# Expert-phase up-projection handshake between TensorE and ScalarE, and the register form of the spaced semaphore waits

A Trainium2 kernel in raw Bass, reviewed for correctness before it was run.

## The reference

~~~python
import numpy as np
import jax
import jax.numpy as jnp
def _softmax(x, axis=-1):
    return jax.nn.softmax(x, axis=axis)
def _gelu(x):
    return jax.nn.gelu(x, approximate=True)
def _silu(x):
    return jax.nn.silu(x)
def _sigmoid(x):
    return jax.nn.sigmoid(x)
def _layernorm(x, axis=-1, eps=1e-05):
    m = jnp.mean(x, axis=axis, keepdims=True)
    v = jnp.var(x, axis=axis, keepdims=True)
    return (x - m) / jnp.sqrt(v + eps)
def _scatter_add(tgt, idx, src, axis=0):
    return tgt.at[idx].add(src)
def _segment_sum(src, seg, n):
    return jax.ops.segment_sum(src, seg, n)
kernel_name = 'mk_xattn_ffn_d1_seqx_r4_0c28ee'
def setup_inputs(seed: int=0):
    np.random.seed(seed)
    _w = jnp.asarray
    def _rec_inputs():
        import jax
        import jax.numpy as jnp
        _rk = jax.random.key(seed)
        x = -0.0002928 + 1 * jax.random.normal(jax.random.fold_in(_rk, 1), (8, 256, 256), jnp.float32)
        _lenS = 256 - jax.random.randint(jax.random.fold_in(_rk, 7), (8,), 0, max(1, 256 // 4) + 1, jnp.int32)
        _lenS2 = 256 - jax.random.randint(jax.random.fold_in(_rk, 8), (8,), 0, max(1, 256 // 4) + 1, jnp.int32)
        _ctx_1024P = jax.random.normal(jax.random.fold_in(_rk, 11), (8, 16, 256), jnp.float32)
        _ctx_1024c = jax.random.dirichlet(jax.random.fold_in(_rk, 511), 0.3 * jnp.ones((16,), jnp.float32), (8, 256))
        _ctx_1024t = jnp.einsum('bsk,bkd->bsd', _ctx_1024c, _ctx_1024P)
        _ctx_1024t = _ctx_1024t * jax.lax.rsqrt(jnp.mean(jnp.square(_ctx_1024t)) + 1e-12) * 0.953939
        ctx_1024 = -1.39393e-06 + 0.999914 * (_ctx_1024t + 0.3 * jax.random.normal(jax.random.fold_in(_rk, 611), (8, 256, 256), jnp.float32))
        return (x, ctx_1024)
    x, ctx_1024 = _rec_inputs()
    def _L0_xattn_setup():
        import jax, jax.numpy as jnp
        import numpy as np
        DIM = 256
        NUM_HEADS = 16
        HEAD_DIM = DIM // NUM_HEADS
        key = jax.random.key(seed)
        ks = jax.random.split(key, 11)
        B, N, C = (2, 512, DIM)
        s = 1.0 / np.sqrt(C)
        inp = {'q': jax.random.normal(ks[0], (B, N, C), jnp.float32), 'k': jax.random.normal(ks[1], (B, N, C), jnp.float32), 'v': jax.random.normal(ks[2], (B, N, C), jnp.float32), 'Wq': jax.random.normal(ks[3], (C, C), jnp.float32) * s, 'bq': jnp.zeros((C,), jnp.float32), 'Wk': jax.random.normal(ks[4], (C, C), jnp.float32) * s, 'bk': jnp.zeros((C,), jnp.float32), 'Wv': jax.random.normal(ks[5], (C, C), jnp.float32) * s, 'bv': jnp.zeros((C,), jnp.float32), 'Wo': jax.random.normal(ks[6], (C, C), jnp.float32) * s, 'bo': jnp.zeros((C,), jnp.float32)}
        return inp
    _L0_xattn_all = _L0_xattn_setup()
    _L0_xattn_in = {k: v for k, v in _L0_xattn_all.items() if k in ('Wq', 'bq', 'Wk', 'bk', 'Wv', 'bv', 'Wo', 'bo')}
    del _L0_xattn_all
    def _L0_ffn_setup():
        import jax, jax.numpy as jnp
        import numpy as np
        B, S, H, M, E, K = (4, 512, 256, 1024, 8, 2)
        key = jax.random.key(seed)
        ks = jax.random.split(key, 6)
        x = jax.random.normal(ks[0], (B, S, H), dtype=jnp.float32)
        Wr = jax.random.normal(ks[1], (E, H), dtype=jnp.float32) * (1.0 / np.sqrt(H))
        W1 = jax.random.normal(ks[2], (E, M, H), dtype=jnp.float32) * np.sqrt(2.0 / (H + M))
        b1 = jax.random.normal(ks[3], (E, M), dtype=jnp.float32) * 1e-06
        W2 = jax.random.normal(ks[4], (E, H, M), dtype=jnp.float32) * np.sqrt(2.0 / (H + M))
        b2 = jax.random.normal(ks[5], (E, H), dtype=jnp.float32) * 1e-06
        return {'x': x, 'Wr': Wr, 'W1': W1, 'b1': b1, 'W2': W2, 'b2': b2}
    _L0_ffn_all = _L0_ffn_setup()
    _L0_ffn_in = {k: v for k, v in _L0_ffn_all.items() if k in ('Wr', 'W1', 'b1', 'W2', 'b2')}
    del _L0_ffn_all
    return {'x': x, 'ctx_1024': ctx_1024, 'L0_xattn_Wq': _L0_xattn_in['Wq'], 'L0_xattn_bq': _L0_xattn_in['bq'], 'L0_xattn_Wk': _L0_xattn_in['Wk'], 'L0_xattn_bk': _L0_xattn_in['bk'], 'L0_xattn_Wv': _L0_xattn_in['Wv'], 'L0_xattn_bv': _L0_xattn_in['bv'], 'L0_xattn_Wo': _L0_xattn_in['Wo'], 'L0_xattn_bo': _L0_xattn_in['bo'], 'L0_ffn_Wr': _L0_ffn_in['Wr'], 'L0_ffn_W1': _L0_ffn_in['W1'], 'L0_ffn_b1': _L0_ffn_in['b1'], 'L0_ffn_W2': _L0_ffn_in['W2'], 'L0_ffn_b2': _L0_ffn_in['b2']}
def reference(x, ctx_1024, L0_xattn_Wq, L0_xattn_bq, L0_xattn_Wk, L0_xattn_bk, L0_xattn_Wv, L0_xattn_bv, L0_xattn_Wo, L0_xattn_bo, L0_ffn_Wr, L0_ffn_W1, L0_ffn_b1, L0_ffn_W2, L0_ffn_b2):
    import jax
    import jax.numpy as jnp
    def _L0_xattn_ref(q, k, v, Wq, bq, Wk, bk, Wv, bv, Wo, bo):
        import jax, jax.numpy as jnp
        import numpy as np
        DIM = 256
        NUM_HEADS = 16
        HEAD_DIM = DIM // NUM_HEADS
        B, Nq, C = q.shape
        Nkv = k.shape[1]
        H, D = (NUM_HEADS, HEAD_DIM)
        qh = (q @ Wq.T + bq).reshape(B, Nq, H, D).transpose(0, 2, 1, 3)
        kh = (k @ Wk.T + bk).reshape(B, Nkv, H, D).transpose(0, 2, 1, 3)
        vh = (v @ Wv.T + bv).reshape(B, Nkv, H, D).transpose(0, 2, 1, 3)
        scale = D ** (-0.5)
        attn = jax.nn.softmax(jnp.einsum('bhqd,bhkd->bhqk', qh, kh) * scale, axis=-1)
        out = jnp.einsum('bhqk,bhkd->bhqd', attn, vh)
        out = out.transpose(0, 2, 1, 3).reshape(B, Nq, C)
        return out @ Wo.T + bo
    def _L0_ffn_ref(x, Wr, W1, b1, W2, b2):
        import jax, jax.numpy as jnp
        import numpy as np
        B, S, H, M, E, K = (4, 512, 256, 1024, 8, 2)
        logits = jnp.einsum('bsh,eh->bse', x, Wr)
        probs = jax.nn.softmax(logits, axis=-1)
        top_v, top_i = jax.lax.top_k(probs, K)
        top_v = top_v / jnp.sum(top_v, axis=-1, keepdims=True)
        out = jnp.zeros_like(x)
        for e in range(E):
            w_e = jnp.sum(jnp.where(top_i == e, top_v, 0.0), axis=-1)
            h = jnp.einsum('bsh,mh->bsm', x, W1[e]) + b1[e]
            h = jax.nn.gelu(h, approximate=False)
            y = jnp.einsum('bsm,hm->bsh', h, W2[e]) + b2[e]
            out = out + y * w_e[..., None]
        return out
    x = x + _L0_xattn_ref(_layernorm(x, axis=-1), ctx_1024, ctx_1024, L0_xattn_Wq, L0_xattn_bq, L0_xattn_Wk, L0_xattn_bk, L0_xattn_Wv, L0_xattn_bv, L0_xattn_Wo, L0_xattn_bo)
    x = x + _L0_ffn_ref(_layernorm(x, axis=-1), L0_ffn_Wr, L0_ffn_W1, L0_ffn_b1, L0_ffn_W2, L0_ffn_b2)
    return x
_drawn_inputs = setup_inputs
def setup_inputs(seed=0):
    import zlib
    import numpy as np
    out = dict(_drawn_inputs(seed))
    spreads = {'L0_xattn_bq': (0.0, 0.1),
     'L0_xattn_bk': (0.0, 0.1),
     'L0_xattn_bv': (0.0, 0.1),
     'L0_xattn_bo': (0.0, 0.1)}
    factors = {}
    for name, (base, spread) in spreads.items():
        noise = np.random.default_rng([zlib.crc32(name.encode()), seed]).standard_normal(out[name].shape)
        drawn = base * np.exp(spread * noise) if base else spread * noise
        out[name] = jnp.asarray(drawn.astype(out[name].dtype))
    for name, factor in factors.items():
        out[name] = (out[name] * factor).astype(out[name].dtype)
    return out
~~~

## The kernel before

This version failed with a data race:

~~~text
PsumBankConflict: PSUM bank conflict (core 0): Activation READ(bank0) and the earlier PE WRITE(bank0) both use PSUM bank 0, partitions 0-31, and nothing orders them: the earlier instruction is PE instruction #2467 and engine Activation is only synchronized with PE instructions through #2458. Two engines may not access one 2048-byte PSUM bank within the same 32-partition quadrant at the same time, reads included and whether or not their bytes overlap (here partitions 0-127 on PE and 0-127 on Activation): the bank is one single-ported RAM per partition and the hardware does not arbitrate. On trn2 the NEFF runs to completion and NRT reports TRAINIUM_NC_ERROR_TYPE_PSUM_COLLISION (NRT_EXEC_COMPLETED_WITH_ERR, code 1004), a colliding read can return corrupted data and a colliding Activation or DVE write is mostly dropped; measured for every pairing of a PE write, an Activation read or write and a DVE read or write in one block, clean across quadrants and across banks. Order the two with a semaphore wait, or put them on different banks. (neuron-cc's scheduler fences such pairs, in a pass concourse does not run; Tile serializes the accesses to each PSUM bank.)
Prior Instruction I-3634 :  PE Matmult out=[dt.float32@bank0_set+256:[[512, 128], [1, 128]]] in=[dt.float16@area_set+5184:[[20480, 128], [1, 128]], dt.float16@expert_weights_set:R[PE_tmp_3632][[65536, 128], [1, 128]]] start_tensor_calc=False stop_tensor_calc=False tile_size=(128, 128) tile_position=(0, 0) 
[cut]
~~~

Parts that the change does not touch are left out, as marked.

~~~python
import concourse.bass as bass
from concourse import mybir
from contextlib import ExitStack
B, N, C = 8, 256, 256
H = 16
D = C // H
E, M = 8, 1024
P = 128
KC = C // P
JT = N // P
MC = M // P
TOK = B * N
PAIRS = TOK * 2
NT = PAIRS // P + E - 1
REG = TOK + P
HR = 64
R3 = 3 * D
VW = D + 2
OW = D + 1
ROW = 272
R_ID, R_W = C, C + 1
EPS = 1e-5
XS, WS, HS = 1024.0, 512.0, 8.0
EW = 2 * 2 * KC * M
EH = EW // 2
CH = 1024
NCH = EH // CH
PRE = 6
LAG_ST, LAG_PV = 2, 4
SLOTS = H + LAG_PV
STEPS = B + 3
def cross_attention_moe(nc, x, ctxT, wqT, wkT, wvT, woT, bqk, bv, bo, wrT, w12, b1, b2, out):
    fp32, fp16, bf16 = mybir.dt.float32, mybir.dt.float16, mybir.dt.bfloat16
    i32, u32 = mybir.dt.int32, mybir.dt.uint32
    ALU, ACT, X = mybir.AluOpType, mybir.ActivationFunctionType, mybir.AxisListType.X
    ds = bass.ds
    q_st = nc.dram_tensor("q_stacked", (B, H, HR, N), fp16, kind="Internal").ap()
    k_st = nc.dram_tensor("k_stacked", (B, H, HR, N), fp16, kind="Internal").ap()
    routed = nc.dram_tensor("routed_rows", (E * REG + P, ROW), fp32, kind="Internal").ap()
    acc = nc.dram_tensor("accumulated", (TOK + P, C), fp32, kind="Internal").ap()
    with ExitStack() as ctx:
        def sb(name, shape, dt=fp32):
            return ctx.enter_context(nc.sbuf_tensor(name, shape, dt))
        Wx = sb("expert_weights", [P, E, EW], fp16)
        spare = Wx[:, PRE:E, :].rearrange("p e w -> p (e w)")
        NQ = 3 * H * N
        NV = 3 * JT * H * VW
# ... lines 48 to 50 left out
        AREA = 10240
# ... lines 52 to 61 left out
        Pe = a(4 * JT * N).rearrange("p (r j n) -> p r j n", r=4, j=JT)
        Pl = a(4 * JT * N // 2).bitcast(fp16).rearrange("p (r j n) -> p r j n", r=4, j=JT)
        ctx_T = a(KC * N).rearrange("p (k n) -> p k n", k=KC)
        xnT = a(KC * N).rearrange("p (k n) -> p k n", k=KC)
        qk32 = a(KC * N).rearrange("p (k n) -> p k n", k=KC)
        k16 = a(KC * N).bitcast(fp16).rearrange("p (s k n) -> p s k n", s=2, k=KC)
        q16 = a(KC * N).bitcast(fp16).rearrange("p (s k n) -> p s k n", s=2, k=KC)
        VAT = a.at
        v32 = a(JT * C).rearrange("p (j c) -> p j c", j=JT)
        o_n = a(JT * C).rearrange("p (j c) -> p j c", j=JT)
        oT = a(KC * N).rearrange("p (k n) -> p k n", k=KC)
        used = a.at
        f = Carve()
        b2_bc = f(E * C).rearrange("p (e c) -> p e c", e=E)
        xr = f(2 * C).rearrange("p (r c) -> p r c", r=2)
        meta = f(2 * 16).rearrange("p (r c) -> p r c", r=2)
        xT = f(2 * 2 * KC * P // 2).bitcast(fp16).rearrange("p (r s n) -> p r s n", r=2, s=2 * KC)
        h32 = f(2 * M).rearrange("p (r m n) -> p r m n", r=2, m=MC)
        hh = f(M).bitcast(fp16).rearrange("p (r m n) -> p r m n", r=2, m=MC)
        hl = f(M).bitcast(fp16).rearrange("p (r m n) -> p r m n", r=2, m=MC)
        y = f(3 * C).rearrange("p (r c) -> p r c", r=3)
        assert f.at <= VAT and used <= AREA
        x_in = sb("x_in", [P, JT, C])
        xn = sb("x_normed", [P, JT, C])
        x_res = sb("x_residual", [P, JT, C])
        x1 = sb("x_attended", [P, JT, C])
        xn2 = sb("x_attended_normed", [P, JT, C])
        rows = sb("rows", [P, JT, ROW])
        rows16 = rows[:, :, :].bitcast(fp16)
        pad = sb("pad_row", [P, ROW])
        xt2 = sb("x_attended_T", [P, JT, 2 * KC, P], fp16)
        wq, wk, wv, wo = (sb(n, [P, KC, C]) for n in ("wq", "wk", "wv", "wo"))
        stage = sb("weights_in", [P, 2, CH])
        bqk_s = sb("bias_qk", [P, 2 * KC])
        bv_bc, bo_bc = sb("bias_v", [P, C]), sb("bias_o", [P, C])
        b1_s = sb("bias_1", [P, E * MC])
        wr32 = sb("router_in", [P, KC, E])
        wr = sb("router", [P, 2, KC, E], fp16)
        id32, id16 = sb("ident32", [P, P]), sb("ident16", [P, P], fp16)
        tri, ones = sb("strict_tri", [P, P], bf16), sb("ones", [P, P], bf16)
        tok = sb("token", [P, TOK // P], i32)
        expert_no = sb("expert_no", [P, E])
        region = sb("region_start", [P, E])
        base = sb("next_row", [P, E])
        mx = sb("maxima", [P, 2 * JT * (H // 2)])
        mrow = sb("minus_max_rows", [2 * JT * (H // 2), P], fp16)
        minus_half = sb("minus_half", [P, JT])
        stats = sb("stats", [P, JT, 6])
        mv = sb("mean_var", [P, JT, 2])
        rstd = sb("rstd", [P, JT])
        stats2 = sb("stats2", [P, JT, 6])
        mv2 = sb("mean_var2", [P, JT, 2])
        rstd2 = sb("rstd2", [P, JT])
        rsum = sb("one_by_sum", [P, JT, 4])
        lg = sb("logits", [P, JT, E])
        top = sb("top_logits", [P, JT, 8])
        topi = sb("top_index", [P, JT, 8], u32)
        topf = sb("top_index_f", [P, JT, 2])
        hot = sb("one_hot", [P, JT, 2, E])
        both = sb("both_hot", [P, JT, E], bf16)
        gap = sb("logit_gap", [P, JT])
        eg = sb("exp_gap", [P, JT])
        den = sb("denominator", [P, JT])
        wt = sb("pair_weight", [P, JT, 2])
        hw = sb("hot_weight", [P, JT, 2, E])
        pos8 = sb("rank_row", [P, JT, E])
        hp = sb("hot_row", [P, JT, 2, E])
        posf = sb("pair_row_f", [P, JT * 2])
        pos = sb("pair_row", [P, JT * 2], u32)
        tn, tni = sb("tiles_f", [1, E]), sb("tiles_i", [1, 2, E], i32)
        tcum = sb("tiles_cum", [1, E])
        one8 = sb("one8", [1, E])
        tix = sb("tile_no", [1, NT])
        tle, tlx = (area[0:1, VAT + i * NT * E:VAT + (i + 1) * NT * E].rearrange("p (t e) -> p t e", e=E)
                    for i in range(2))
        tex, trow = sb("tile_expert_f", [1, NT]), sb("tile_row_f", [1, NT])
        tskip = sb("tile_skip", [1, NT])
        te_i, tr_i = sb("tile_expert", [1, NT], i32), sb("tile_row", [1, NT], i32)
        pad_at = sb("pad_start", [1, E], i32)
        bank = [ctx.enter_context(nc.psum_tensor(f"bank{i}", [P, 512], fp32)) for i in range(8)]
        S_b = [bank[i][:, :].rearrange("p (j n) -> p j n", j=JT) for i in (0, 1)]
        T_b = [bank[i][:, :].rearrange("p (j n) -> p j n", j=JT) for i in (2, 3)]
        O_b = [bank[i][:, 0:JT * 4 * OW].rearrange("p (j h d) -> p j h d", j=JT, h=4) for i in (4, 5)]
        J_b = [bank[6], bank[7]]
        sems = {}
        def sem(name):
            if name not in sems:
                sems[name] = ctx.enter_context(nc.semaphore(name))
            return sems[name]
        def wait(eng, name, value):
            if isinstance(value, int) and value <= 0:
                return
            eng.wait_ge(sem(name), value)
        def wait_apart(eng, name, value):
            if not isinstance(value, int):
                value = eng.compute_val(value)
                eng.wait_ge(sem("iotas"), 4)
            wait(eng, name, value)
        uses = [("k", 0, 0), ("v", 1, 0), ("oT", 0, 3), ("xT", 1, 0), ("q", 0, 0), ("x1", 1, 3), ("rowT", 0, 3),
                ("logit", 1, 3), ("rank", 0, 3), ("maxT", 1, 1)]
        def bank_of(name):
            return next(b for n, b, _ in uses if n == name)
        def wait_bank(eng, name, t, static):
            at = next(i for i, u in enumerate(uses) if u[0] == name)
            step, i = 0, at
            while True:
                i -= 1
                if i < 0:
                    i, step = len(uses) - 1, step + 1
                n, b, stage = uses[i]
                if static and t - step < 0:
                    return
                if b == uses[at][1] and (not static or 0 <= t - step - stage < B):
                    wait(eng, n + "_read", t - step - stage + 1)
                    return
        class Chain:
            def __init__(self, name, per):
                self.name, self.per, self.k = name, per, 0
            def did(self, ins):
                self.k += 1
                ins.then_inc(sem(self.name), 1)
            def wait(self, eng, b, apart=False):
                (wait_apart if apart else wait)(eng, self.name, self.per * b + self.k)
            def close(self):
                assert self.k == self.per, (self.name, self.k)
                self.k = 0
        def stages(t, static):
            return [t - s if not static or 0 <= t - s < B else None for s in range(4)]
        def pipeline(eng, step):
            for t in range(4):
                step(t, True)
            with eng.Fori(4, B) as t:
                step(t, False)
            for t in range(B, STEPS):
                step(t, True)
        def expert_of(t, static):
            return t - 2 if not static or 0 <= t - 2 < PRE else None
        block = ctx.enter_context(nc.Block())
        @block.sync
        def _(sp):
            def load(dst, src, name):
                sp.dma_start(dst, src).then_inc(sem(name), 16)
            def load_x(b):
                load(x_in[:, :, :], x[ds(b * N, N), :].rearrange("(j p) c -> p j c", p=P), "x_in")
            def load_ctx(b):
                load(ctx_T, ctxT[ds(b, 1), :, :].rearrange("b (k p) n -> p (b k) n", p=P), "ctx_in")
            load_x(0)
            load_ctx(0)
            load(wk[:, :, :], wkT.rearrange("(k p) c -> p k c", p=P), "wk_in")
            load(bqk_s[:, :], bqk, "bqk_in")
            load(wv[:, :, :], wvT.rearrange("(k p) c -> p k c", p=P), "wv_in")
            load(bv_bc[:, :], bv.partition_broadcast(P), "bv_in")
            load(wq[:, :, :], wqT.rearrange("(k p) c -> p k c", p=P), "wq_in")
            load(wo[:, :, :], woT.rearrange("(k p) c -> p k c", p=P), "wo_in")
            load(bo_bc[:, :], bo.partition_broadcast(P), "bo_in")
            load(wr32[:, :, :], wrT.rearrange("(k p) e -> p k e", p=P), "wr_in")
            load(b1_s[:, :], b1, "b1_in")
            wait_apart(sp, "pad_made", 2)
            load(q_st[:, :, R3, :].rearrange("b h n -> (b h) n"), pad[:, 0:N // 2].bitcast(fp16), "q_zero_out")
            load(routed[E * REG:E * REG + P, :], pad[:, :], "pad_out")
            load(acc[TOK:TOK + P, :], pad[:, 0:C], "acc_pad_out")
            def load_weights(e, c):
                n = NCH * e + c
                wait_apart(sp, "w_high", n - 1)
                wait_apart(sp, "w_low", n - 1)
                load(stage[:, c % 2, :], w12[ds(e, 1), :, c * CH:(c + 1) * CH].rearrange("e p w -> (e p) w"),
                     f"w_in{c % 2}")
            def step(t, static):
                b_a, b_s, b_c, b_d = stages(t, static)
                e = expert_of(t, static)
                if b_a is not None and (not static or b_a > 0):
                    wait_apart(sp, "xn_done", 2 * b_a)
                    load_x(b_a)
                    wait_apart(sp, "v_mm", b_a)
                    load_ctx(b_a)
                if e is not None:
                    load_weights(e, 0)
                    load_weights(e, 1)
                if b_d is not None:
                    wait_apart(sp, "x1_read", b_d)
                    load(x_res[:, :, :], x[ds(b_d * N, N), :].rearrange("(j p) c -> p j c", p=P), "x_res_in")
                if b_a is not None:
                    wait_apart(sp, "k_split", b_a + 1)
                    for r, part in enumerate((0, 1, 0)):
                        for c in range(KC):
                            load(k_st[ds(b_a, 1), c * 8:c * 8 + 8, r * D:(r + 1) * D, :].rearrange(
                                "b h d n -> (b h) d n"), k16[:, part, c, :], "k_out")
                    wait_apart(sp, "k_out", 96 * (b_a + 1))
                    wait_apart(sp, "k_back", 16 * b_a)
                    wait_apart(sp, "st_mm", H * (b_a - 2))
                    wait_apart(sp, "qkv_const", 4)
# ... lines 253 to 308 left out
        def _(pe):
# ... lines 310 to 362 left out
                    for j in range(JT):
                        last = nc.tensor.transpose(ps[:, k, j * P:(j + 1) * P], src[:, j, k * P:(k + 1) * P], id32[:, :])
                last.then_inc(sem(name + "_mm"), 1)
            def step(t, static):
                b_a, b_s, b_c, b_d = stages(t, static)
                for i in range(SLOTS):
                    if b_a is not None:
                        if i == 0:
                            wait(pe, "ctx_in", 16 * (b_a + 1))
                            wait(pe, "wk_in", 16)
                            project_T("k", wk, ctx_T, b_a, t, static)
                        if i == 1:
                            wait(pe, "wv_in", 16)
                            project("v", wv, ctx_T, t, static)
                    if b_d is not None and i == 2:
                        wait(pe, "o_read", 4 * (b_d + 1))
                        transposed("oT", o_n, t, static)
                    if b_a is not None:
                        if i == 3:
                            wait(pe, "xn_done", 2 * (b_a + 1))
                            wait(pe, "consts", 4)
                            transposed("xT", xn, t, static)
                        if i == 5:
                            wait(pe, "xT_read", b_a + 1)
                            wait(pe, "wq_in", 16)
                            project_T("q", wq, xnT, b_a, t, static)
                    if b_d is not None:
                        if i == 6:
                            wait(pe, "oT_read", b_d + 1)
                            wait(pe, "wo_in", 16)
                            project("x1", wo, oT, t, static)
                        if i == 10:
                            wait_bank(pe, "rowT", t, static)
                            wait(pe, "row_parts", b_d + 1)
                            ps = J_b[bank_of("rowT")][:, :].bitcast(fp16).rearrange("p (j s n) -> p j s n", j=JT, s=4)
                            for j in range(JT):
                                for s in range(2 * KC):
                                    last = nc.tensor.transpose(ps[:, j, s, :], rows16[:, j, s * P:(s + 1) * P], id16[:, :])
                            last.then_inc(sem("rowT_mm"), 1)
                        if i == 12:
                            wait_bank(pe, "logit", t, static)
                            wait(pe, "rowT_read", b_d + 1)
                            wait(pe, "router_split", 2)
                            for j in range(JT):
                                ps = J_b[bank_of("logit")][:, j * E:(j + 1) * E]
                                for k in range(KC):
                                    mm(ps, xt2[:, j, k, :], wr[:, 0, k, :], start=k == 0, stop=False)
                                    mm(ps, xt2[:, j, k, :], wr[:, 1, k, :], start=False, stop=False)
                                    last = mm(ps, xt2[:, j, KC + k, :], wr[:, 0, k, :], start=False, stop=k == KC - 1)
                            last.then_inc(sem("logit_mm"), 1)
                        if i == 15:
                            wait_bank(pe, "rank", t, static)
                            wait(pe, "both_hot", b_d + 1)
                            ps = J_b[bank_of("rank")]
                            mm(ps[:, 0:E], tri[:, :], both[:, 0, :], start=True, stop=True)
                            mm(ps[:, E:2 * E], tri[:, :], both[:, 1, :], start=True, stop=False)
                            mm(ps[:, E:2 * E], ones[:, :], both[:, 0, :], start=False, stop=True)
                            mm(ps[:, 2 * E:3 * E], ones[:, :], both[:, 0, :], start=True, stop=False)
                            mm(ps[:, 2 * E:3 * E], ones[:, :], both[:, 1, :], start=False, stop=True).then_inc(
                                sem("rank_mm"), 1)
                    if b_s is not None:
                        if i < H:
                            attend_scores(b_s, i)
                        if i == H + 2:
                            wait_bank(pe, "maxT", t, static)
                            wait(pe, "max_done", H * (b_s + 1))
                            nc.tensor.transpose(J_b[bank_of("maxT")][0:32, 0:P], mx[:, :], id32[:, :]).then_inc(
                                sem("maxT_mm"), 1)
                    if b_c is not None:
                        if LAG_ST <= i < H + LAG_ST:
                            attend_scores_T(b_c, i - LAG_ST)
                        if i >= LAG_PV:
                            attend_values(b_c, i - LAG_PV)
            pipeline(pe, step)
            def tile_T(t, p):
                wait(pe, "rows_in", 16 * (t + 1))
                wait(pe, "tile_T_read", t)
                ps = bank[6][:, 0:2 * P].bitcast(fp16).rearrange("p (s n) -> p s n", s=2 * KC)
                src = xr[:, p, :].bitcast(fp16)
                for s in range(2 * KC):
                    last = nc.tensor.transpose(ps[:, s, :], src[:, s * P:(s + 1) * P], id16[:, :])
                last.then_inc(sem("tile_T_mm"), 1)
            def up(t, p):
                e = pe.value_load(te_i[0:1, ds(t, 1)], min_val=0, max_val=E - 1)
                wait(pe, "tile_T_read", t + 1)
                for m in range(MC):
                    if m % 4 == 0:
                        wait(pe, "gelu_done", MC * (t - 2) + m + 4)
                    ps = bank[2 * p + m // 4][:, (m % 4) * P:(m % 4 + 1) * P]
                    for k in range(KC):
                        at = k * M + m * P
                        hi, lo = Wx[:, ds(e, 1), at:at + P], Wx[:, ds(e, 1), EH + at:EH + at + P]
                        mm(ps, hi, xT[:, p, k, :], start=k == 0, stop=False)
                        mm(ps, hi, xT[:, p, KC + k, :], start=False, stop=False)
                        last = mm(ps, lo, xT[:, p, k, :], start=False, stop=k == KC - 1)
                    last.then_inc(sem("up_mm"), 1)
            def down(t, p):
                e = pe.value_load(te_i[0:1, ds(t, 1)], min_val=0, max_val=E - 1)
                wait(pe, "y_read", t - 1)
                ps = bank[4 + p][:, 0:C]
                for m in range(MC):
                    if m % 4 == 0:
                        wait(pe, "h_split", 2 * t + m // 4 + 1)
                    at = KC * M + m * C
                    hi, lo = Wx[:, ds(e, 1), at:at + C], Wx[:, ds(e, 1), EH + at:EH + at + C]
                    mm(ps, hh[:, p, m, :], hi, start=m == 0, stop=False)
                    mm(ps, hh[:, p, m, :], lo, start=False, stop=False)
                    last = mm(ps, hl[:, p, m, :], hi, start=False, stop=m == MC - 1)
                last.then_inc(sem("down_mm"), 1)
            wait(pe, "table", 3)
            wait(pe, "w_high", NCH * E)
            wait(pe, "w_low", NCH * E)
            tile_T(0, 0)
            up(0, 0)
            tile_T(1, 1)
            up(1, 1)
            tile_T(2, 0)
            down(0, 0)
            up(2, 0)
            tile_T(3, 1)
            down(1, 1)
            with pe.Fori(3, NT - 2, 2) as t:
                up(t, 1)
                tile_T(t + 1, 0)
                down(t - 1, 0)
                up(t + 1, 0)
                tile_T(t + 2, 1)
                down(t, 1)
            up(NT - 2, 1)
            tile_T(NT - 1, 0)
            down(NT - 3, 0)
            up(NT - 1, 0)
            down(NT - 2, 1)
            down(NT - 1, 0)
        @block.scalar
        def _(act):
            A = nc.scalar.activation
            def w_high(e, c):
                n = NCH * e + c
                wait(act, f"w_in{c % 2}", 32 * e + 16 * (c // 2 + 1))
                A(Wx[:, ds(e, 1), c * CH:(c + 1) * CH], stage[:, c % 2, :], ACT.Copy, scale=WS).then_inc(sem("w_high"), 1)
            def step(t, static):
                b_a, b_s, b_c, b_d = stages(t, static)
                e = expert_of(t, static)
                for i in range(SLOTS):
                    if b_a is not None:
                        if i in (0, 5):
                            name, dst, bias = (("k", k16, bqk_s[:, KC:2 * KC]), ("q", q16, bqk_s[:, 0:KC]))[i == 5]
                            wait(act, name + "_mm", b_a + 1)
                            if i == 0:
                                wait(act, "bqk_in", 16)
                                wait(act, "q_split", b_a)
                                wait(act, "k_out", 96 * b_a)
                            else:
                                wait(act, "k_split", b_a + 1)
                                wait(act, "q_out", 96 * b_a)
                            ps = J_b[bank_of(name)][:, :].rearrange("p (c n) -> p c n", c=KC)
                            for c in range(KC):
                                A(qk32[:, c, :], ps[:, c, :], ACT.Identity, bias=bias[:, c:c + 1])
                                last = A(dst[:, 0, c, :], ps[:, c, :], ACT.Identity, bias=bias[:, c:c + 1])
                            last.then_inc(sem(name + "_read"), 1)
                        if i == 2:
                            wait(act, "v_read", b_a + 1)
                            wait(act, "pv_mm", H * (b_a - 2))
                            wait(act, "qkv_const", 4)
                            A(Vh[:, ds(b_a % 3, 1), :, :, 0:D].rearrange("p r j h d -> p (r j) h d"),
                              v32.rearrange("p j (h d) -> p j h d", h=H), ACT.Copy).then_inc(sem("v_high"), 1)
                        if i == 4:
                            wait(act, "xT_mm", b_a + 1)
                            wait(act, "q_mm", b_a)
                            A(xnT, J_b[bank_of("xT")][:, :].rearrange("p (k n) -> p k n", k=KC), ACT.Copy).then_inc(
                                sem("xT_read"), 1)
                    if b_d is not None:
                        if i == 3:
                            wait(act, "oT_mm", b_d + 1)
                            wait(act, "x1_mm", b_d)
                            A(oT, J_b[bank_of("oT")][:, :].rearrange("p (k n) -> p k n", k=KC), ACT.Copy).then_inc(
                                sem("oT_read"), 1)
                        if i == 11:
                            wait(act, "rowT_mm", b_d + 1)
                            wait(act, "logit_mm", b_d)
                            ps = J_b[bank_of("rowT")][:, :].bitcast(fp16).rearrange("p (j s n) -> p j s n", j=JT, s=4)
                            A(xt2[:, :, :, :], ps, ACT.Copy).then_inc(sem("rowT_read"), 1)
                        if i == 14:
                            wait(act, "gap", b_d + 1)
                            wait(act, "pair_weight", b_d)
                            A(eg[:, :], gap[:, :], ACT.Exp).then_inc(sem("exp_gap"), 1)
                    if b_c is not None and LAG_ST <= i < H + LAG_ST:
                        h = i - LAG_ST
                        wait(act, "st_mm", H * b_c + h + 1)
                        wait(act, "pv_mm", H * b_c + h - 3)
                        A(Pe[:, h % 4, :, :], T_b[h % 2], ACT.Exp, scale=float(D) ** -0.5).then_inc(sem("exp_done"), 1)
                    if e is not None and i in (6, 9, 12, 16):
                        w_high(e, (6, 9, 12, 16).index(i))
                    if b_s is not None and i == H + 2:
                        wait(act, "maxT_mm", b_s + 1)
                        wait(act, "max_row_in", 64 * b_s)
                        A(mrow[:, :], J_b[bank_of("maxT")][0:32, 0:P], ACT.Copy, scale=-1.0).then_inc(sem("maxT_read"), 1)
                        wait(act, "maxT_read", b_s + 1)
                        for s in range(2):
                            for j in range(JT):
                                at = (s * JT + j) * (H // 2)
                                act.dma_start(Qs[s * HR + R3:s * HR + R3 + 1, ds(b_s % 3, 1), s::2,
                                                 j * P:(j + 1) * P].rearrange("p r h n -> p (r h) n"),
                                              mrow[at:at + H // 2, :]).then_inc(sem("max_row_in"), 16)
            pipeline(act, step)
            wait(act, "pv_mm", H * B)
            for e in range(PRE, E):
                for c in range(NCH):
                    w_high(e, c)
            def copy_T(t, p):
                wait(act, "tile_T_mm", t + 1)
                wait(act, "up_mm", MC * (t - 1))
                ps = bank[6][:, 0:2 * P].bitcast(fp16).rearrange("p (s n) -> p s n", s=2 * KC)
                A(xT[:, p, :, :], ps, ACT.Copy).then_inc(sem("tile_T_read"), 1)
            def gelu(t, p):
                e = act.value_load(te_i[0:1, ds(t, 1)], min_val=0, max_val=E - 1)
                for m in range(MC):
                    if m % 4 == 0:
                        wait(act, "h_split", 2 * (t - 2) + m // 4 + 1)
                    wait(act, "up_mm", MC * t + m + 1)
                    ps = bank[2 * p + m // 4][:, (m % 4) * P:(m % 4 + 1) * P]
                    A(h32[:, p, m, :], ps, ACT.Gelu, bias=b1_s[:, ds(e * MC + m, 1)], scale=1 / (XS * WS)).then_inc(
                        sem("gelu_done"), 1)
            wait(act, "table", 3)
            wait(act, "b1_in", 16)
            copy_T(0, 0)
            gelu(0, 0)
            copy_T(1, 1)
            gelu(1, 1)
            copy_T(2, 0)
            gelu(2, 0)
            copy_T(3, 1)
            with act.Fori(3, NT - 2, 2) as t:
                gelu(t, 1)
                copy_T(t + 1, 0)
                gelu(t + 1, 0)
                copy_T(t + 2, 1)
            gelu(NT - 2, 1)
            copy_T(NT - 1, 0)
            gelu(NT - 1, 0)
        @block.vector
        def _(dve):
            V = nc.vector
            ln1, ln2 = Chain("ln1_steps", 2), Chain("ln2_steps", 5)
            route = Chain("route_steps", 11)
            V.memset(pad[:, :], 0.0).then_inc(sem("pad_zero"), 1)
            wait(dve, "pad_zero", 1)
            wait(dve, "iotas", 4)
            V.tensor_scalar(pad[:, R_ID:R_ID + 1].bitcast(i32), tok[:, 0:1], TOK, None, ALU.add).then_inc(sem("pad_made"), 2)
            V.memset(spare[:, 0:NQ + NV].bitcast(u32), 0).then_inc(sem("qv_zero"), 1)
            V.memset(spare[:, NQ + NV:NQ + 2 * NV].bitcast(u32), 0).then_inc(sem("qkv_const"), 1)
            V.memset(Ks, 1.0).then_inc(sem("qkv_const"), 1)
            wait(dve, "qv_zero", 1)
            V.memset(Vh[:, :, :, :, D:D + 1], 1.0).then_inc(sem("qkv_const"), 1)
            V.memset(rows[:, :, :], 0.0).then_inc(sem("qkv_const"), 1)
            V.memset(one8[:, :], 1.0).then_inc(sem("table_const"), 1)
            wait(dve, "wr_in", 16)
            V.tensor_scalar(wr[:, 0, :, :], wr32[:, :, :], WS, None, ALU.mult).then_inc(sem("router_split"), 1)
            wait(dve, "router_split", 1)
            V.scalar_tensor_tensor(out=wr[:, 1, :, :], in0=wr32[:, :, :], scalar=WS, in1=wr[:, 0, :, :],
                                   op0=ALU.mult, op1=ALU.subtract).then_inc(sem("router_split"), 1)
            def w_low(e, c):
                n = NCH * e + c
                wait(dve, "w_high", n + 1)
                at = c * CH
                V.scalar_tensor_tensor(out=Wx[:, ds(e, 1), EH + at:EH + at + CH].rearrange("p e w -> p (e w)"),
                                       in0=stage[:, c % 2, :], scalar=WS,
                                       in1=Wx[:, ds(e, 1), at:at + CH].rearrange("p e w -> p (e w)"),
                                       op0=ALU.mult, op1=ALU.subtract).then_inc(sem("w_low"), 1)
            def norm_stats(src, st, m, chain, b):
                for j in range(JT):
                    last = V.bn_stats(st[:, j, :], src[:, j, :])
                chain.did(last)
                chain.wait(dve, b, True)
                for j in range(JT):
                    last = V.bn_aggr(m[:, j, :], st[:, j, :])
                chain.did(last)
            def step(t, static):
                b_a, b_s, b_c, b_d = stages(t, static)
                e = expert_of(t, static)
                for i in range(SLOTS):
                    if b_a is not None:
                        if i == 0:
                            wait(dve, "x_in", 16 * (b_a + 1))
                            wait(dve, "xn_done", 2 * b_a)
                            norm_stats(x_in, stats, mv, ln1, b_a)
                            ln1.close()
                        if i == 1:
                            wait(dve, "k_read", b_a + 1)
                            wait(dve, "k_out", 96 * b_a)
                            V.tensor_tensor(k16[:, 1, :, :], qk32, k16[:, 0, :, :], ALU.subtract).then_inc(
                                sem("k_split"), 1)
                            wait(dve, "v_mm", b_a + 1)
                            wait(dve, "bv_in", 16)
                            wait(dve, "v_high", b_a)
                            wait(dve, "v_split", b_a)
                            V.tensor_tensor(v32, J_b[bank_of("v")][:, :].rearrange("p (j c) -> p j c", j=JT),
                                            bv_bc[:, :].unsqueeze(1).broadcast_to([P, JT, C]), ALU.add).then_inc(
                                sem("v_read"), 1)
                        if i == 2:
                            wait(dve, "rstd", b_a + 1)
                            wait(dve, "xT_mm", b_a)
                            for j in range(JT):
                                V.tensor_scalar(xn[:, j, :], x_in[:, j, :], mv[:, j, 0:1], rstd[:, j:j + 1],
                                                ALU.subtract, ALU.mult).then_inc(sem("xn_done"), 1)
                        if i == 3:
                            wait(dve, "v_high", b_a + 1)
                            wait(dve, "v_read", b_a + 1)
                            r = ds(b_a % 3, 1)
                            V.tensor_tensor(Vl[:, r, :, :, 0:D].rearrange("p r j h d -> p (r j) h d"),
                                            v32.rearrange("p j (h d) -> p j h d", h=H),
                                            Vh[:, r, :, :, 0:D].rearrange("p r j h d -> p (r j) h d"),
                                            ALU.subtract).then_inc(sem("v_split"), 1)
                        if i == 6:
                            wait(dve, "q_read", b_a + 1)
# ... lines 679 to 813 left out
            def split_hidden(t, p):
                for g in range(2):
                    m = slice(4 * g, 4 * g + 4)
                    wait(dve, "gelu_done", MC * t + 4 * g + 4)
                    if g == 0:
                        wait(dve, "down_mm", t - 1)
# ... lines 820 to 852 left out
        def _(pool):
            G = nc.gpsimd
# ... lines 855 to 920 left out
_ARGS = ["x", "ctxT", "wqT", "wkT", "wvT", "woT", "bqk", "bv", "bo", "wrT", "w12", "b1", "b2"]
def kernel(x, ctx_1024, L0_xattn_Wq, L0_xattn_bq, L0_xattn_Wk, L0_xattn_bk, L0_xattn_Wv, L0_xattn_bv, L0_xattn_Wo,
# ... lines 923 to 930 left out
    w1 = np.asarray(L0_ffn_W1).transpose(0, 2, 1).reshape(E, KC, P, M).transpose(0, 2, 1, 3).reshape(E, P, KC * M)
    w2 = np.asarray(L0_ffn_W2).transpose(0, 2, 1).reshape(E, MC, P, C).transpose(0, 2, 1, 3).reshape(E, P, MC * C)
    arrays = {
        "x": flat(np.asarray(x).reshape(TOK, C)),
# ... lines 935 to 948 left out
    args = [nc.dram_tensor(f"in_{n}", arrays[n].shape, mybir.dt.from_np(arrays[n].dtype), kind="ExternalInput").ap()
            for n in _ARGS]
    res = nc.dram_tensor("out_x", (B, N, C), mybir.dt.float32, kind="ExternalOutput").ap()
# ... lines 952 to 955 left out
~~~

## The change

The expert phase should let ScalarE read an up-projection PSUM bank only after TensorE has finished all four 128-column groups in that bank. `up_mm` therefore counts finished banks, two per tile, and the waits in `gelu` and `copy_T` are rescaled to that count. Separately, `wait_apart` materialises its loop-dependent threshold with `to_reg`, places the always-satisfied `iotas` wait after it, and then waits on that register.

~~~diff
--- before.py
+++ after.py
@@ -153,9 +153,9 @@
                 return
             eng.wait_ge(sem(name), value)
         def wait_apart(eng, name, value):
             if not isinstance(value, int):
-                value = eng.compute_val(value)
+                value = eng.to_reg(value)
                 eng.wait_ge(sem("iotas"), 4)
             wait(eng, name, value)
         uses = [("k", 0, 0), ("v", 1, 0), ("oT", 0, 3), ("xT", 1, 0), ("q", 0, 0), ("x1", 1, 3), ("rowT", 0, 3),
                 ("logit", 1, 3), ("rank", 0, 3), ("maxT", 1, 1)]
@@ -454,9 +454,10 @@
                         hi, lo = Wx[:, ds(e, 1), at:at + P], Wx[:, ds(e, 1), EH + at:EH + at + P]
                         mm(ps, hi, xT[:, p, k, :], start=k == 0, stop=False)
                         mm(ps, hi, xT[:, p, KC + k, :], start=False, stop=False)
                         last = mm(ps, lo, xT[:, p, k, :], start=False, stop=k == KC - 1)
-                    last.then_inc(sem("up_mm"), 1)
+                    if m % 4 == 3:
+                        last.then_inc(sem("up_mm"), 1)
             def down(t, p):
                 e = pe.value_load(te_i[0:1, ds(t, 1)], min_val=0, max_val=E - 1)
                 wait(pe, "y_read", t - 1)
                 ps = bank[4 + p][:, 0:C]
@@ -571,17 +572,17 @@
                 for c in range(NCH):
                     w_high(e, c)
             def copy_T(t, p):
                 wait(act, "tile_T_mm", t + 1)
-                wait(act, "up_mm", MC * (t - 1))
+                wait(act, "up_mm", 2 * (t - 1))
                 ps = bank[6][:, 0:2 * P].bitcast(fp16).rearrange("p (s n) -> p s n", s=2 * KC)
                 A(xT[:, p, :, :], ps, ACT.Copy).then_inc(sem("tile_T_read"), 1)
             def gelu(t, p):
                 e = act.value_load(te_i[0:1, ds(t, 1)], min_val=0, max_val=E - 1)
                 for m in range(MC):
                     if m % 4 == 0:
                         wait(act, "h_split", 2 * (t - 2) + m // 4 + 1)
-                    wait(act, "up_mm", MC * t + m + 1)
+                        wait(act, "up_mm", 2 * t + m // 4 + 1)
                     ps = bank[2 * p + m // 4][:, (m % 4) * P:(m % 4 + 1) * P]
                     A(h32[:, p, m, :], ps, ACT.Gelu, bias=b1_s[:, ds(e * MC + m, 1)], scale=1 / (XS * WS)).then_inc(
                         sem("gelu_done"), 1)
             wait(act, "table", 3)
~~~

## The check

The check is the build for the chip, then a run in the instruction-level simulator with its race detector on. The run must end, and the outputs must be finite and agree with the reference within bounds. The ways it can end:

A. it passes
B. a data race: two accesses to the same memory (SBUF, PSUM or DRAM) that nothing orders, a PSUM bank conflict among them
C. a semaphore race: a wait that different increments can meet, or an increment or clear that is not ordered with a wait and can change what the wait sees
D. deadlock or hang: instructions wait on each other for ever, whether the build finds the cycle, the simulator stops, or the run times out
E. NaN or inf turns up in an output or on the way
F. wrong values: finite, but they differ from the reference by more than the check allows
G. a read of memory that was never written or still holds another tile's data, or an access out of bounds
H. the build refuses the kernel: no space, an operand or instruction that the hardware rules do not allow, or a check of the builder such as low-precision accumulation
I. the chip stops the program with an error

## The review, before the run

**Up-projection banks (the reported conflict).** `up` writes `bank[2 * p + m // 4]`, so m = 0..3 share one bank and m = 4..7 the next. Before the change, ScalarE read column group 0 while the PE wrote later groups of the same bank. Now `if m % 4 == 3: last.then_inc(sem("up_mm"), 1)` fires after the 24th matmul of a bank. Tile t, half g, brings the count to 2t+g+1, and `gelu` waits for `2 * t + m // 4 + 1` at m = 0 and m = 4. For t = 0 the waits are 1 and 2; for t = 38 they are 77 and 78, and the total is 39·2 = 78. One increment on the last matmul covers the earlier ones because, as the Trainium skill's TensorE page says, matmuls complete in program order.

**Reuse of those banks.** `up` waits `gelu_done` at `MC * (t - 2) + m + 4`. For t = 2 that is 4 and 8, which means all four reads of the matching bank by tile 0. `gelu_done` still rises eight per tile. For t = 3, the first loop trip, it is 12 and 16, which is tile 1 on the same p. The order holds in both directions for the whole bank.

**Accumulation flags.** Four groups share a bank, and each opens with `start=k == 0`. They run one after another, so a later clear of the written-bits finds the earlier sums complete.

**xT.** `copy_T(t)` overwrites `xT[:, p]`, last read by `up(t-2)`, which ends at 2(t-2)+2 = 2(t-1). The wait is `2 * (t - 1)`: copy_T(2) needs 2, copy_T(3) needs 4, and copy_T(38) needs 74. All are exact.

**Bank 6.** `tile_T(t)` waits for `tile_T_read` ≥ t, and `copy_T(t)` waits for `tile_T_mm` ≥ t+1. This is one write and one read in strict alternation.

**Banks 4 and 5.** `down(t)` waits `y_read` ≥ t-1, which covers tile t-2 on the same p. `down_mm` is raised only after the last matmul.

**Loop coverage.** NT = 39. Both `Fori(3, NT - 2, 2)` loops run t = 3..35, and the tails handle 36 to 38 with matching parity. There are 39 calls each of `up`, `gelu`, `copy_T` and `down`.

**Deadlock.** `up` has no wait between m = 4g and m = 4g+3, so coarser counting cannot make the PE wait on ScalarE inside a bank. The call order on each engine is unchanged. `h_split` at `2 * (t - 2) + m // 4 + 1` still refers two tiles back.

**Phase change.** The PE reaches the expert phase after `max_done`, `exp_done` and `o_read` chains for the last batch. The earlier run got through the attention pipeline, `tile_T(0, 0)` and the first `copy_T` before the reported conflict.

**Other readers of `up_mm`.** In the visible code only `copy_T` and `gelu` wait on it. `split_hidden` uses `gelu_done`. A stale wait at eight per tile in an omitted part would hang, but no other engine reads those banks or `xT` in what is shown.

**`wait_apart`.** This place deserves the least trust. `eng.to_reg(value)` must yield something `wait_ge` accepts, recomputed on every trip. The call sits inside the loop body, so the computation is emitted there, and the register is read two instructions later without being rewritten. `isinstance(value, int)` is false for it, so the skip in `wait` is not taken. The remaining risks are register pressure on SP or the type being refused.

**Unproven remainder.** The earlier run stopped at the first GELU read, so the hidden split, the output scaling and the DRAM accumulation into `acc` did not run to the end. Much of that is omitted. The visible waits there look consistent: `down_mm` ≥ t-1 guards the reuse of `hh` and `hl`.

**Numerics.** The change alters no arithmetic. Split fp16 operands at scales 1024 and 512 stay far below the fp16 limit.

Chances: A 0.67, B 0.11, C 0.04, D 0.05, E 0.01, F 0.05, G 0.02, H 0.04, I 0.01.

Forecast: A

## The result

The version passed the check.

## Why

**The reported conflict.** The earlier run failed on bank 0 with an Activation read against a PE write whose output is `bank0_set+256`. In `up`, bank 0 belongs to p = 0 and m = 0..3. The old code raised `up_mm` after every column group, and `gelu` read a group as soon as its own count arrived. The PE was meanwhile free to write the next group of the same bank. The bytes were disjoint, but the Trainium skill's PSUM page says the hazard goes by bank and 32-partition quadrant, not by address.

**PE write before ScalarE read.** The increment now sits under `if m % 4 == 3:`, on the last matmul of a bank. Tile t, half g, brings the count to 2t + g + 1. `gelu` waits for `2 * t + m // 4 + 1` at m = 0 and m = 4, which is the same number. With NT = 39 the last wait is 78 and the total is 78. A threshold one lower would let ScalarE in while the PE still writes the bank. This slip was not run; the earlier failure is of the same kind.

**ScalarE read before PE rewrite.** `gelu_done` still rises eight per tile, and `up` waits for `MC * (t - 2) + m + 4` at m = 0 and m = 4. For t = 2 these are 4 and 8, which are tile 0's reads of the first and second bank. Both directions are therefore ordered per bank.

**All waits had to be rescaled together.**
- Suppose `gelu` had kept `MC * t + m + 1`. At t = 0, m = 2 it would want 3, while `up(0)` gives only 2.
  - The third increment comes from `up(1)`, which waits for `tile_T_read` ≥ 2.
  - That needs `copy_T(1)`, which ScalarE issues after `gelu(0)`. Both engines would stop (not run).
- Suppose `copy_T` had kept `MC * (t - 1)`. `copy_T(2)` would want 8, while `up(0)` and `up(1)` give 4.
  - `up(2)` waits for `tile_T_read` ≥ 3, which only `copy_T(2)` supplies. This too would hang (not run).

The pass also rules out a blocking leftover `up_mm` wait in the lines left out.

**xT reuse.** `copy_T(t)` waits for `2 * (t - 1)`, the end of `up(t - 2)`, the last reader of that half of `xT`. ScalarE issues `gelu(t - 1)` before `copy_T(t)`, and that call has already waited for 2t. The `copy_T` wait is therefore implied; it can do harm only if it is too large.

**Four groups in one bank.** Each group opens with `start=k == 0`. The groups run one after another, so clearing the written-bits over the bank finds earlier sums complete. Interleaving the groups would make a partial sum be overwritten.

**`wait_apart`.** `value = eng.to_reg(value)` is emitted inside the loop body. The pass shows that the builder accepts it and that the simulator found no race and no hang with it.

**Not settled.** The two edits were run together. No run shows the `up_mm` change with `compute_val`, or says why that call was replaced. The printed part of the earlier report names neither, so it gives no sign that `compute_val` was at fault. The later expert stages are partly left out; that they hold rests on the pass, not on lines that can be read.

## On a chip

The pass covers order and values as the simulator models them; nothing shown runs this version on a chip. It stays open whether small differences in the attention output could change an expert choice at a near tie in the router logits.

## The review in hindsight

The forecast was right. The deciding step was the count: 2t+g+1 on the PE against `2 * t + m // 4 + 1` on ScalarE, checked at t = 0 and t = 38 and against the total of 78. It was followed by the reverse direction through `gelu_done`.

There is one small flaw and one omission.

"The tails handle 36 to 38" is loose. `up(36)` is issued in the last loop trip as `up(t + 1, 0)`, and of the four calls that the review counts only `down` has 36 in its tail.

The review also called the `copy_T` values exact without noticing that ScalarE's own earlier wait in `gelu(t - 1)` already covers them. That would have closed the xT question sooner.

## What to carry to other kernels

When several matmul outputs share one PSUM bank, hand the bank over as a whole: raise the semaphore on the last matmul into it, and make the next writer wait for all reads of it. When the unit of a semaphore changes, rewrite every wait on it, and check the first tile, the last tile and the grand total with numbers. For a wait left in the old unit, follow engine order to see whether the missing increments can ever come.
